# Two graph-attention layers followed by a top-two mixture-of-experts feed-forward layer

A Trainium2 kernel in raw Bass, and a series of changes to it. Each change is traced through the code, then its result is given.

The kernel runs in phases, each with its own `nc.Block()`: edge planning, weights, projection, softmax shift and edge sums for two attention layers, then routing, experts and combination. Inside a block each engine has its own program, and counted semaphores order the engines against one another and each engine against its own earlier results. Node tiles (`NT` = 49) and edge steps (`STEPS` = 208) go through buffers of two or four sets, with the first and last steps unrolled and the middle in a `Fori`. `Done` counts the instructions of an engine that are passed to it and waits for each. `Carrier` is a small `tensor_tensor` on `kp.cell` placed after a group of waits; Vector uses columns 0 and 1 of `kp.cell`, and Pool uses columns 2 and 3.

## The inputs

The reference program's inputs, by name, type and shape:

~~~text
x: float32 [6250, 256]
src: int32 [200000]
dst: int32 [200000]
L0_gnn_W1: float32 [256, 256]
L0_gnn_att_src1: float32 [4, 64]
L0_gnn_att_dst1: float32 [4, 64]
L0_gnn_b1: float32 [256]
L0_gnn_W2: float32 [256, 256]
L0_gnn_att_src2: float32 [1, 256]
L0_gnn_att_dst2: float32 [1, 256]
L0_gnn_b2: float32 [256]
L0_ffn_gate_w: float32 [256, 8]
L0_ffn_gate_b: float32 [8]
L0_ffn_W1: float32 [8, 256, 512]
L0_ffn_b1: float32 [8, 512]
L0_ffn_W2: float32 [8, 512, 256]
L0_ffn_b2: float32 [8, 256]
~~~

## The kernel

This version passes the check below. Parts that the changes do not touch are left out, as marked.

~~~python
import concourse.bass as bass
from concourse import mybir
from contextlib import ExitStack
F32 = mybir.dt.float32
I32 = mybir.dt.int32
U32 = mybir.dt.uint32
ALU = mybir.AluOpType
ACT = mybir.ActivationFunctionType
AX = mybir.AxisListType
RMAX = bass.bass_isa.ReduceOp.max
P = 128
N = 6250
E = 200000
D = 256
HEADS = 4
HID = 512
EXPERTS = 8
NT = -(-N // P)
LAST = N - (NT - 1) * P
W = 256
G = W // P
WINDOWS = -(-E // W)
WROWS = -(-WINDOWS // 16) * 16
STEP_ITEMS = 4
ST = STEP_ITEMS * G
STEPS = -(-(WINDOWS + NT - 1) // (2 * STEP_ITEMS)) * 2
ITEMS = STEPS * STEP_ITEMS
BLOCKS = -(-ITEMS // P)
NOWHERE = 8191
SLOPE = 0.2
SAFE_SPREAD = 16.0
BIG = 1.0e30
SLOT_TILES = (2 * N + EXPERTS * (P - 1)) // P
SLOT_TILES += SLOT_TILES % 2
SLOTS = SLOT_TILES * P
class Done:
    def __init__(self, eng, sem, base=0):
        self.eng, self.sem, self.base, self.n = eng, sem, base, 0
    def then_wait(self, instruction, carrier=None, before=0):
        self.n += 1
        instruction.then_inc(self.sem, 1)
        self.eng.wait_ge(self.sem, self.base + self.n)
        if carrier is not None:
            carrier.after_waits(before)
class Carrier:
    def __init__(self, eng, vector_or_gpsimd, cell, sem):
        self.eng, self.ops, self.cell, self.sem = eng, vector_or_gpsimd, cell, sem
    def after_waits(self, before):
        if not number(before) or before > 0:
            self.eng.wait_ge(self.sem, before)
        self.ops.tensor_tensor(self.cell[:, 1:2], self.cell[:, 0:1], self.cell[:, 0:1], ALU.add).then_inc(self.sem, 1)
def steps(eng, count, body, ways=2):
    for step in range(ways):
        body(step, step, 0)
    tail = count - ways - count % ways
    with eng.Fori(1, tail // ways) as turn:
        for way in range(ways):
            body(turn * ways + way, way, turn)
    for step in range(tail, count):
        body(step, step % ways, step // ways)
def number(step):
    return isinstance(step, int)
def early(step):
    return number(step) and step < 2
def build(nc, x, src, dst, w1, a_src1, a_dst1, b1, w2, a_src2, a_dst2, b2,
          gate_w, gate_b, fw1, fb1, fw2, fb2, out):
    with ExitStack() as ctx:
        keep = Buffers(nc, ctx)
        k = keep.sb
        keep.ident = k("ident", [P, P], F32)
        keep.ones = k("ones", [P, P], F32)
        keep.cell = k("cell", [P, 4], F32)
        keep.col = k("col", [P, P], F32)
        keep.bank = [ctx.enter_context(nc.psum_tensor(f"bank{n}", [P, 512], F32)) for n in range(8)]
        keep.acc = k("acc", [P, NT + 1, D + HEADS], F32)
        dram = lambda name, shape, dt: nc.dram_tensor(name, shape, dt, kind="Internal").ap()
        keep.src_win = dram("src_windows", [WROWS, W], I32)
        keep.dst_win = dram("dst_windows", [WROWS, W], I32)
        keep.tile_row = dram("tile_row", [BLOCKS, P], I32)
        keep.table = [dram("table1", [NT * P, D + HEADS], F32), dram("table2", [NT * P, D + 1], F32)]
        keep.mid = dram("mid_x", [NT * P, D], F32)
        keep.sent = dram("sent", [SLOTS, D], F32)
        keep.back = dram("back", [SLOTS, D], F32)
        keep.expert_row = dram("expert_row", [1, P], I32)
        with ExitStack() as edge_ctx:
# ... lines 86 to 94 left out
            weights_phase(nc, keep, eb, 1, w1, a_src1, a_dst1, HEADS)
            project_phase(nc, keep, eb, 1, HEADS, x, None)
            shift_phase(nc, keep, eb, 1, HEADS)
            edge_phase(nc, keep, eb, 1, HEADS)
            weights_phase(nc, keep, eb, 2, w2, a_src2, a_dst2, 1)
            project_phase(nc, keep, eb, 2, 1, None, b1)
            shift_phase(nc, keep, eb, 2, 1)
            edge_phase(nc, keep, eb, 2, 1, clear=keep.sent)
# ... lines 103 to 118 left out
class Buffers:
    def __init__(self, nc, ctx, sems=None):
        self.nc, self.ctx = nc, ctx
        self.sems = [] if sems is None else sems
    def within(self, ctx):
        return Buffers(self.nc, ctx, self.sems)
    def sb(self, name, shape, dt):
        return self.ctx.enter_context(self.nc.sbuf_tensor(name, shape, dt))
    def sem(self, name):
        self.sems.append(self.nc.alloc_semaphore(name=name))
        return self.sems[-1]
# ... lines 130 to 133 left out
def plan_phase(nc, kp, eb, src, dst):
    main = E // W
    rest = E - main * W
    with ExitStack() as ctx:
# ... lines 138 to 175 left out
        with nc.Block() as block:
            @block.gpsimd
            def _(pool):
                done = Done(pool, pool_done)
                done.then_wait(nc.gpsimd.memset(kp.ident[:, :], 0.0))
                nc.gpsimd.affine_select(out=kp.ident[:, :], in_=kp.ident[:, :], compare_op=ALU.not_equal, fill=1.0,
                                        base=0, pattern=[[-1, P]], channel_multiplier=1).then_inc(const_done, 1)
                nc.gpsimd.iota(kp.col[:, :], [[1, P]], base=0, channel_multiplier=0,
                               allow_small_or_imprecise_dtypes=True).then_inc(const_done, 1)
                nc.gpsimd.iota(low[:, :], [[P, NT + 1]], base=0, channel_multiplier=0,
                               allow_small_or_imprecise_dtypes=True).then_inc(const_done, 1)
                nc.gpsimd.iota(item[:, :], [[P, BLOCKS]], base=0, channel_multiplier=1,
                               allow_small_or_imprecise_dtypes=True).then_inc(const_done, 1)
                pool.wait_ge(win_ready, 1)
                for blk in range(BLOCKS):
                    if blk >= 2:
                        pool.wait_ge(val_ready, 2 * (blk - 1))
                    for n, table in enumerate((kp.src_win, kp.dst_win)):
                        pool.indirect_dma_start(raw[:, blk % 2, n, :], None, table,
                                                bass.IndirectOffsetOnAxis(win_i[:, blk:blk + 1], 0)).then_inc(
                                                    raw_in[blk % 2], 16)
# ... lines 197 to 222 left out
            def _(dve):
# ... lines 224 to 226 left out
                nc.vector.memset(zero[:, :], 0.0)
                nc.vector.memset(kp.cell[:, :], 0.0)
                nc.vector.memset(eb.du[:, NT, :], 0.0)
                nc.vector.memset(kp.acc[:, NT, :], 0.0)
# ... lines 231 to 259 left out
                for blk in range(BLOCKS):
# ... lines 261 to 264 left out
                    nc.vector.tensor_scalar(val[:, blk % 2, 1, :], raw[:, blk % 2, 1, :], low_of[:, blk:blk + 1],
                                            None, ALU.subtract).then_inc(val_ready, 1)
            @block.tensor
            def _(pe):
                pe.wait_ge(count_ready, 1)
                nc.tensor.matmul(kp.bank[0][:, 0:NT + 1], kp.ones[0:rows, :], count[:, :], start=True, stop=True
                                 ).then_inc(c_ready, 1)
                for blk in range(BLOCKS):
                    pe.wait_ge(val_ready, 2 * (blk + 1))
                    if blk >= 2:
                        pe.wait_ge(stored, 4 * (blk - 1))
                    for n in range(2):
                        for g in range(G):
                            last = nc.tensor.transpose(kp.bank[1 + 2 * (blk % 2) + n][:, g * P:(g + 1) * P],
                                                       val[:, blk % 2, n, g * P:(g + 1) * P], kp.ident[:, :])
                    last.then_inc(turned, 1)
            @block.scalar
            def _(act):
                for blk in range(BLOCKS):
                    act.wait_ge(turned, blk + 1)
                    few = min(P, ITEMS - blk * P)
                    for n, dest in enumerate((eb.src_idx, eb.dst_loc)):
                        for g in range(G):
                            nc.scalar.copy(dest[:, blk * P:blk * P + few, g],
                                           kp.bank[1 + 2 * (blk % 2) + n][:, g * P:g * P + few]).then_inc(stored, 1)
                act.wait_ge(stored, 4 * BLOCKS)
# ... lines 291 to 305 left out
            def _(sp):
                for c in range(2):
                    sp.dma_start(eb.wx[:, c, 0:D], w[c * P:(c + 1) * P, :]).then_inc(w_in, 16)
                sp.wait_ge(zeroed, 1)
                with nc.allow_non_contiguous_dma(reason="one column of attention weights per head"):
                    for n, vec in enumerate((a_src, a_dst)):
                        for h in range(heads):
                            for r0 in range(h * per, (h + 1) * per, min(per, P)):
                                c, p0, m = r0 // P, r0 % P, min(per, P)
                                sp.dma_start(a[p0:p0 + m, c, n * heads + h:n * heads + h + 1],
                                             vec[h:h + 1, r0 - h * per:r0 - h * per + m].rearrange("o m -> m o")
                                             ).then_inc(a_in, 16)
            @block.vector
            def _(dve):
                nc.vector.memset(a[:, :, :], 0.0).then_inc(zeroed, 1)
                dve.wait_ge(turned, 1)
                for c in range(2):
                    last = nc.vector.tensor_copy(wt[:, c, :], kp.bank[c][:, 0:D])
                last.then_inc(wt_ready, 1)
                dve.wait_ge(product, 1)
                for c in range(2):
                    last = nc.vector.tensor_copy(eb.wx[:, c, D:D + 2 * heads], kp.bank[2 + c][:, 0:2 * heads])
                last.then_inc(copied, 1)
                dve.wait_ge(copied, 1)
            @block.tensor
            def _(pe):
                pe.wait_ge(w_in, 32)
                for c in range(2):
                    for o in range(2):
                        last = nc.tensor.transpose(kp.bank[o][:, c * P:(c + 1) * P], eb.wx[:, c, o * P:(o + 1) * P],
                                                   kp.ident[:, :])
                last.then_inc(turned, 1)
                pe.wait_ge(wt_ready, 1)
                pe.wait_ge(a_in, 16 * 2 * heads * max(1, per // P))
                for c in range(2):
                    for o in range(2):
                        last = nc.tensor.matmul(kp.bank[2 + c][:, 0:2 * heads], wt[:, o, c * P:(c + 1) * P],
                                                a[:, o, :], start=(o == 0), stop=(o == 1))
                last.then_inc(product, 1)
def project_phase(nc, kp, eb, layer, heads, x, bias):
    table = kp.table[layer - 1]
    R = D + heads
    C = D + 2 * heads
    OWN = 3 if layer == 1 else 5
    with ExitStack() as ctx:
        b = kp.within(ctx)
        xt = b.sb(f"xt_{layer}", [P, 2, D], F32)
        y = b.sb(f"y_{layer}", [P, 2, D], F32)
        yt = b.sb(f"yt_{layer}", [P, 2, D], F32)
        st = b.sb(f"st_{layer}", [P, 6], F32)
        mv = b.sb(f"mv_{layer}", [P, 2], F32)
        rs = b.sb(f"rs_{layer}", [P, HEADS], F32)
# ... lines 358 to 376 left out
        with nc.Block() as block:
            @block.sync
            def _(sp):
                if bias is not None:
                    sp.dma_start(bias_b[:, :], bias.unsqueeze(0).to_broadcast([P, D])).then_inc(bias_in, 16)
                def load(t, j, pair):
                    if not early(t):
                        sp.wait_ge(y_ready, t - 1)
                    few = LAST if number(t) and t == NT - 1 else P
                    if few < P:
                        sp.dma_start(xt[0:few, j, :], x[t * P:t * P + few, :]).then_inc(x_in[j], 16)
                    else:
                        sp.dma_start(xt[:, j, :], x[bass.ds(t * P, P), :]).then_inc(x_in[j], 16)
                if layer == 1:
                    sp.wait_ge(xt_zeroed, 1)
                    steps(sp, NT, load)
            @block.gpsimd
            def _(pool):
                def store(t, j, pair):
                    pool.wait_ge(kept, t + 1)
                    pool.dma_start(table[bass.ds(t * P, P), :], kp.acc[:, t, 0:R]).then_inc(table_out, 16)
                steps(pool, NT, store)
                pool.wait_ge(table_out, 16 * NT)
            @block.vector
            def _(dve):
                done = Done(dve, dve_done)
                met = Carrier(dve, nc.vector, kp.cell[:, 0:2], b.sem(f"norm_waits_met_{layer}"))
                def norm(t, j, pair):
                    done.base, done.n = t * OWN, 0
                    dve.wait_ge(x_in[j], (pair + 1) * 16)
                    done.then_wait(nc.vector.bn_stats(st[:, :], xt[:, j, :]), carrier=met, before=t)
                    done.then_wait(nc.vector.bn_aggr(mv[:, :], st[:, :]))
                    nc.vector.tensor_single_scalar(rs[:, 0:1], mv[:, 1:2], 1e-5, ALU.add).then_inc(var_ready, 1)
                    dve.wait_ge(std_ready, t + 1)
                    done.then_wait(nc.vector.reciprocal(rs[:, 1:2], rs[:, 1:2]))
                    if not early(t):
                        dve.wait_ge(turned, t - 1)
                    last = nc.vector.tensor_scalar(y[:, j, :], xt[:, j, :], mv[:, 0:1], rs[:, 1:2],
                                                   ALU.subtract, ALU.mult)
                    last.then_inc(y_ready, 1)
                def finish(t, j, pair):
                    done.base, done.n = t * OWN, 0
                    a = kp.acc[:, t, 0:D].rearrange("p (h f) -> p h f", h=HEADS)
                    o = xt[:, j, :]
                    done.then_wait(nc.vector.tensor_scalar(rs[:, :], kp.acc[:, t, D:D + HEADS], 1e-16, None, ALU.add))
                    done.then_wait(nc.vector.reciprocal(rs[:, :], rs[:, :]))
                    done.then_wait(nc.vector.tensor_tensor(
# ... lines 424 to 438 left out
                if layer == 1:
                    nc.vector.memset(xt[:, :, :], 0.0).then_inc(xt_zeroed, 1)
                else:
                    dve.wait_ge(bias_in, 16)
                make(0, 0, 0)
                make(1, 1, 0)
                keep(0, 0, 0)
                with dve.Fori(1, NT // 2) as pair:
                    make(pair * 2, 0, pair)
                    keep(pair * 2 - 1, 1, pair - 1)
# ... lines 449 to 456 left out
            def _(pe):
                def turn_tile(t, j):
                    pe.wait_ge(y_ready, t + 1)
                    if not early(t):
                        pe.wait_ge(yt_ready, t - 1)
                    for c in range(2):
                        last = nc.tensor.transpose(turn[j][:, c * P:(c + 1) * P], y[:, j, c * P:(c + 1) * P],
                                                   kp.ident[:, :])
                    last.then_inc(turned, 1)
                def multiply(t, j):
                    pe.wait_ge(yt_ready, t + 1)
                    if not early(t):
                        pe.wait_ge(copied, t - 1)
                    for c in range(2):
                        last = nc.tensor.matmul(prod[j][:, 0:C], yt[:, j, c * P:(c + 1) * P], eb.wx[:, c, 0:C],
                                                start=(c == 0), stop=(c == 1))
                    last.then_inc(product, 1)
                turn_tile(0, 0)
                turn_tile(1, 1)
                multiply(0, 0)
                with pe.Fori(1, NT // 2) as pair:
                    turn_tile(pair * 2, 0)
                    multiply(pair * 2 - 1, 1)
                    turn_tile(pair * 2 + 1, 1)
                    multiply(pair * 2, 0)
                turn_tile(NT - 1, 0)
                multiply(NT - 2, 1)
                multiply(NT - 1, 0)
            @block.scalar
            def _(act):
                def copy_turned(t, j, pair):
                    if layer == 1:
                        act.wait_ge(var_ready, t + 1)
                        nc.scalar.activation(rs[:, 1:2], rs[:, 0:1], ACT.Sqrt).then_inc(std_ready, 1)
                    if layer == 2:
                        act.wait_ge(neg_ready, t + 1)
                        nc.scalar.activation(neg[:, j, :], neg[:, j, :], ACT.Exp).then_inc(exp_ready, 1)
                    act.wait_ge(turned, t + 1)
                    if not early(t):
                        act.wait_ge(product, t - 1)
                    nc.scalar.copy(yt[:, j, :], turn[j][:, 0:D]).then_inc(yt_ready, 1)
                steps(act, NT, copy_turned)
def shift_phase(nc, kp, eb, layer, heads):
    H = heads
    R = D + H
    with ExitStack() as ctx:
# ... lines 503 to 523 left out
        turned = b.sem(f"slow_turned_{layer}")
        taken = b.sem(f"slow_taken_{layer}")
        arg_ready = b.sem(f"self_arg_ready_{layer}")
        ws_ready = b.sem(f"self_weight_ready_{layer}")
        s_all = eb.sd[:, :, 0:H]
        d_all = eb.sd[:, :, H:2 * H]
        with nc.Block() as block:
            @block.gpsimd
            def _(pool):
                pool.wait_ge(ends_ready, 1)
                nc.gpsimd.partition_all_reduce(all_ends[:, 0:2 * H], ends[:, 0:2 * H], P, RMAX
                                               ).then_inc(all_ready, 1)
                pool.wait_ge(wide_ready, 1)
                is_wide = pool.value_load(wide[0:1, 0:1], min_val=0, max_val=1)
                met = Carrier(pool, nc.gpsimd, kp.cell[:, 2:4], b.sem(f"slow_waits_met_{layer}"))
                with pool.If(is_wide > 0):
                    with pool.Fori(0, ITEMS) as i:
                        pool.wait_ge(idx_ready, i + 1)
                        met.after_waits(i)
                        for g in range(G):
                            pool.indirect_dma_start(row[:, g, :], None, kp.table[layer - 1],
                                                    bass.IndirectOffsetOnAxis(idx[:, g:g + 1], 0)).then_inc(row_in, 16)
            @block.scalar
            def _(act):
                act.wait_ge(wide_ready, 1)
                is_wide = act.value_load(wide[0:1, 0:1], min_val=0, max_val=1)
                with act.If(is_wide > 0):
                    with act.Fori(0, ITEMS) as i:
                        act.wait_ge(taken, i)
                        nc.scalar.copy(idx[:, :], eb.src_idx[:, i, :]).then_inc(idx_ready, 1)
                act.wait_ge(arg_ready, 1)
                nc.scalar.activation(ws[:, :, 0:H], z[:, :, 0:H], ACT.Exp).then_inc(ws_ready, 1)
            @block.tensor
            def _(pe):
                pe.wait_ge(wide_ready, 1)
                is_wide = pe.value_load(wide[0:1, 0:1], min_val=0, max_val=1)
                with pe.If(is_wide > 0):
                    with pe.Fori(0, ITEMS) as i:
                        pe.wait_ge(cand_ready, i + 1)
                        for g in range(G):
                            for h in range(H):
                                last = nc.tensor.transpose(kp.bank[g][:, h * P:(h + 1) * P], cand[:, g, h, :],
                                                           kp.ident[:, :])
                        last.then_inc(turned, 1)
            @block.vector
            def _(dve):
# ... lines 570 to 584 left out
                with dve.If(is_wide > 0):
# ... lines 586 to 588 left out
                    with dve.Fori(0, ITEMS) as i:
# ... lines 590 to 597 left out
                        for g in range(G):
                            for h in range(H):
                                last = nc.vector.tensor_scalar(cand[:, g, h, :], pen[:, g, :],
                                                               row[:, g, D + h:D + h + 1], None, ALU.add)
                        last.then_inc(cand_ready, 1)
                        dve.wait_ge(turned, i + 1)
                        for g in range(G):
                            last = nc.vector.tensor_reduce(
                                best[:, g * H:(g + 1) * H],
                                kp.bank[g][:, 0:H * P].rearrange("p (h e) -> p h e", h=H), AX.X, ALU.max)
                            slow.then_wait(last)
                        for g in range(1, G):
                            slow.then_wait(nc.vector.tensor_tensor(best[:, 0:H], best[:, 0:H],
                                                                   best[:, g * H:(g + 1) * H], ALU.max))
                        nc.vector.tensor_tensor(eb.seg[:, t, 0:H], eb.seg[:, t, 0:H], best[:, 0:H], ALU.max
                                                ).then_inc(taken, 1)
                        dve.wait_ge(taken, i + 1)
                dve.wait_ge(dve_done, done.n)
                done.then_wait(nc.vector.tensor_copy(eb.du[:, 0:NT, 0:H], d_all))
                done.then_wait(nc.vector.tensor_tensor(z[:, :, 0:H], eb.seg[:, 0:NT, 0:H], d_all, ALU.add))
                done.then_wait(nc.vector.scalar_tensor_tensor(eb.du[:, 0:NT, H:2 * H], z[:, :, 0:H], SLOPE,
                                                              z[:, :, 0:H], ALU.mult, ALU.max))
                done.then_wait(nc.vector.tensor_tensor(z[:, :, 0:H], s_all, d_all, ALU.add))
                done.then_wait(nc.vector.scalar_tensor_tensor(z[:, :, 0:H], z[:, :, 0:H], SLOPE, z[:, :, 0:H],
                                                              ALU.mult, ALU.max))
                done.then_wait(nc.vector.tensor_tensor(z[:, :, 0:H], z[:, :, 0:H], eb.du[:, 0:NT, H:2 * H],
                                                       ALU.subtract))
                nc.vector.tensor_single_scalar(z[:, :, 0:H], z[:, :, 0:H], 0.0, ALU.min).then_inc(arg_ready, 1)
                dve.wait_ge(ws_ready, 1)
# ... lines 627 to 630 left out
def edge_phase(nc, kp, eb, layer, heads, clear=None):
    H = heads
    R = D + H
    table = kp.table[layer - 1]
    SETS = 4
    with ExitStack() as ctx:
# ... lines 637 to 658 left out
        zeros_ready = b.sem(f"zeros_ready_{layer}")
        sent_zeroed = b.sem(f"sent_zeroed_{layer}")
        with nc.Block() as block:
            if clear is not None:
                @block.sync
                def _(sp):
                    sp.wait_ge(zeros_ready, 1)
                    sp.dma_start(clear.rearrange("(n p) d -> p n d", p=P),
                                 zeros[:, :].unsqueeze(1).to_broadcast([P, SLOT_TILES, D])).then_inc(sent_zeroed, 16)
                    sp.wait_ge(sent_zeroed, 16)
            @block.gpsimd
            def _(pool):
                met = Carrier(pool, nc.gpsimd, kp.cell[:, 2:4], b.sem(f"gather_waits_met_{layer}"))
                def gather(s, way, turn):
                    pool.wait_ge(idx_ready, s + 1)
                    if not number(s) or s >= SETS:
                        pool.wait_ge(summed, s - SETS + 1)
                    met.after_waits(s)
                    for n in range(ST):
                        pool.indirect_dma_start(rows[:, way, n, 0:R], None, table,
                                                bass.IndirectOffsetOnAxis(idx[:, way, n:n + 1], 0)).then_inc(
                                                    rows_in[way], 16)
                steps(pool, STEPS, gather, SETS)
            @block.scalar
            def _(act):
                def stage(s, way, turn):
                    if not number(s) or s >= SETS:
                        act.wait_ge(rows_in[way], turn * (16 * ST))
                    nc.scalar.copy(idx[:, way, :], eb.src_idx[:, bass.ds(s * STEP_ITEMS, STEP_ITEMS), :]
                                   ).then_inc(idx_ready, 1)
# ... lines 689 to 700 left out
                def step(s, way, turn):
                    if not number(s) or s + 2 < STEPS:
                        stage(s + 2, (way + 2) % SETS, turn + (way + 2) // SETS)
                    if not number(s) or s + 1 < STEPS:
                        copy_hit(s + 1, (way + 1) % 2)
                    weigh(s, way, turn)
# ... lines 707 to 711 left out
            def _(pe):
                def turn_hit(s, par):
                    pe.wait_ge(hit_ready, s + 1)
                    if not number(s) or s >= 1:
                        pe.wait_ge(hit_t_ready, s * 2)
                    for n in range(ST):
# ... lines 718 to 732 left out
                def sum_rows(s, way):
                    pe.wait_ge(scaled, s + 1)
                    if not number(s) or s >= 1:
                        pe.wait_ge(added, s * STEP_ITEMS)
                    for m in range(STEP_ITEMS):
# ... lines 738 to 742 left out
                def step(s, way, turn):
                    more = not number(s) or s + 1 < STEPS
                    if more:
                        turn_hit(s + 1, (way + 1) % 2)
# ... lines 747 to 753 left out
            def _(dve):
# ... lines 755 to 785 left out
                def step(s, way, turn):
                    make_arg(s, way, turn)
                    if not number(s) or s >= 1:
                        add_sums(s - 1)
                    if not number(s) or s + 1 < STEPS:
                        make_hit(s + 1, (way + 1) % 2)
                    scale_rows(s, way)
# ... lines 793 to 797 left out
def route_norm_phase(nc, kp, fb, x, b2, gate_w, fw1, fw2, fb1, fb2):
    OWN = 6
    with ExitStack() as ctx:
        b = kp.within(ctx)
        xt = b.sb("mid_xt", [P, 2, D], F32)
        y = b.sb("mid_y", [P, 2, D], F32)
        yt = b.sb("mid_yt", [P, 2, D], F32)
        st = b.sb("mid_st", [P, 6], F32)
        mv = b.sb("mid_mv", [P, 2], F32)
        rs = b.sb("mid_rs", [P, 3], F32)
# ... lines 808 to 823 left out
        with nc.Block() as block:
            @block.sync
            def _(sp):
                sp.dma_start(bias_b[:, :], b2.unsqueeze(0).to_broadcast([P, D])).then_inc(small_in, 16)
                with nc.allow_non_contiguous_dma(reason="gate weights, 8 columns"):
                    sp.dma_start(gate[:, :, :], gate_w.rearrange("(c p) e -> p c e", p=P)).then_inc(small_in, 16)
                sp.wait_ge(zeroed, 1)
                def load(t, j, pair):
                    if not early(t):
                        sp.wait_ge(mid_out[j], pair * 16)
                        sp.wait_ge(y_ready, t - 1)
                    if number(t) and t == NT - 1:
                        sp.dma_start(xt[0:LAST, j, :], x[t * P:N, :]).then_inc(x_in[j], 16)
                    else:
                        sp.dma_start(xt[:, j, :], x[bass.ds(t * P, P), :]).then_inc(x_in[j], 16)
                steps(sp, NT, load)
            @block.gpsimd
            def _(pool):
                def store(t, j, pair):
                    pool.wait_ge(mid_ready, t + 1)
                    pool.dma_start(kp.mid[bass.ds(t * P, P), :], xt[:, j, :]).then_inc(mid_out[j], 16)
                steps(pool, NT, store)
                for j in range(2):
                    pool.wait_ge(mid_out[j], 16 * ((NT + 1 - j) // 2))
            @block.vector
            def _(dve):
                done = Done(dve, dve_done)
                met = Carrier(dve, nc.vector, kp.cell[:, 0:2], b.sem("mid_waits_met"))
                def make(t, j, pair):
                    done.base, done.n = t * OWN, 0
                    o = xt[:, j, :]
                    done.then_wait(nc.vector.tensor_scalar(rs[:, 0:1], kp.acc[:, t, D:D + 1], 1e-16, None, ALU.add))
                    done.then_wait(nc.vector.reciprocal(rs[:, 0:1], rs[:, 0:1]))
                    dve.wait_ge(x_in[j], (pair + 1) * 16)
                    if not early(t):
                        dve.wait_ge(y_kept, t - 1)
                        dve.wait_ge(turned, t - 1)
                    done.then_wait(nc.vector.scalar_tensor_tensor(y[:, j, :], kp.acc[:, t, 0:D], rs[:, 0:1],
                                                                  bias_b[:, :], ALU.mult, ALU.add))
                    nc.vector.tensor_tensor(o, o, y[:, j, :], ALU.add).then_inc(mid_ready, 1)
                    dve.wait_ge(mid_ready, t + 1)
                    done.then_wait(nc.vector.bn_stats(st[:, :], o), carrier=met, before=t)
                    done.then_wait(nc.vector.bn_aggr(mv[:, :], st[:, :]))
                    nc.vector.tensor_single_scalar(rs[:, 1:2], mv[:, 1:2], 1e-5, ALU.add).then_inc(var_ready, 1)
                    dve.wait_ge(std_ready, t + 1)
                    done.then_wait(nc.vector.reciprocal(rs[:, 2:3], rs[:, 2:3]))
                    nc.vector.tensor_scalar(y[:, j, :], o, mv[:, 0:1], rs[:, 2:3], ALU.subtract, ALU.mult
                                            ).then_inc(y_ready, 1)
                def keep(t, j):
                    dve.wait_ge(product, t + 1)
                    nc.vector.tensor_single_scalar(fb.logits[:, t, :], kp.bank[2 + j][:, 0:EXPERTS], 1.0, ALU.mult
                                                   ).then_inc(kept, 1)
                nc.vector.memset(xt[:, :, :], 0.0).then_inc(zeroed, 1)
                dve.wait_ge(small_in, 32)
                make(0, 0, 0)
                make(1, 1, 0)
                keep(0, 0)
                with dve.Fori(1, NT // 2) as pair:
                    make(pair * 2, 0, pair)
                    keep(pair * 2 - 1, 1)
# ... lines 884 to 890 left out
            def _(pe):
                def turn_tile(t, j):
                    pe.wait_ge(y_ready, t + 1)
                    if not early(t):
                        pe.wait_ge(yt_ready, t - 1)
                    for c in range(2):
                        last = nc.tensor.transpose(kp.bank[j][:, c * P:(c + 1) * P], y[:, j, c * P:(c + 1) * P],
                                                   kp.ident[:, :])
                    last.then_inc(turned, 1)
                def multiply(t, j):
                    pe.wait_ge(yt_ready, t + 1)
                    if not early(t):
                        pe.wait_ge(kept, t - 1)
                    for c in range(2):
                        last = nc.tensor.matmul(kp.bank[2 + j][:, 0:EXPERTS], yt[:, j, c * P:(c + 1) * P],
                                                gate[:, c, :], start=(c == 0), stop=(c == 1))
                    last.then_inc(product, 1)
                pe.wait_ge(small_in, 32)
                turn_tile(0, 0)
                turn_tile(1, 1)
                multiply(0, 0)
                with pe.Fori(1, NT // 2) as pair:
                    turn_tile(pair * 2, 0)
                    multiply(pair * 2 - 1, 1)
                    turn_tile(pair * 2 + 1, 1)
                    multiply(pair * 2, 0)
                turn_tile(NT - 1, 0)
                multiply(NT - 2, 1)
                multiply(NT - 1, 0)
            @block.scalar
            def _(act):
# ... lines 922 to 937 left out
def route_phase(nc, kp, fb, gate_b):
    X = EXPERTS
    with ExitStack() as ctx:
# ... lines 941 to 969 left out
        with nc.Block() as block:
            @block.sync
            def _(sp):
                sp.dma_start(gb[:, :], gate_b.unsqueeze(0).to_broadcast([P, X])).then_inc(gb_in, 16)
            @block.gpsimd
            def _(pool):
                nc.gpsimd.iota(down[:, :], [[-1, X]], base=X, channel_multiplier=0,
                               allow_small_or_imprecise_dtypes=True).then_inc(const_done, 1)
                nc.gpsimd.iota(node[:, :], [[0, 1]], base=0, channel_multiplier=1,
                               allow_small_or_imprecise_dtypes=True).then_inc(const_done, 1)
                nc.gpsimd.affine_select(out=lower[:, :], in_=kp.ones[:, :], compare_op=ALU.is_gt, fill=0.0,
                                        base=0, pattern=[[1, P]], channel_multiplier=-1).then_inc(const_done, 1)
                pool.wait_ge(slots_ready, 1)
                for t in range(NT):
                    few = LAST if t == NT - 1 else P
                    for a in range(2):
                        pool.indirect_dma_start(kp.sent, bass.IndirectOffsetOnAxis(fb.slot[0:few, a, t:t + 1], 0),
                                                kp.acc[0:few, t, 0:D], None).then_inc(tokens_sent, 16)
                pool.wait_ge(tokens_sent, 16 * 2 * NT)
            @block.scalar
            def _(act):
                act.wait_ge(arg_ready, 1)
                nc.scalar.activation(prob[:, :, :], tmp[:, :, :], ACT.Exp).then_inc(exp_ready, 1)
            @block.tensor
            def _(pe):
                pe.wait_ge(sel_ready, 1)
                pe.wait_ge(const_done, 3)
                sel = tmp[:, :, :].rearrange("p t e -> p (t e)")
                nc.tensor.matmul(kp.bank[0][:, 0:NT * X], lower[:, :], sel, start=True, stop=True)
                nc.tensor.matmul(kp.bank[1][:, 0:NT * X], kp.ones[:, :], sel, start=True, stop=True
                                 ).then_inc(ranked, 1)
            @block.vector
            def _(dve):
# ... lines 1003 to 1025 left out
                done.then_wait(tt(tmp[:, :, :], one[:, 0, :, :], one[:, 1, :, :], ALU.add))
                done.then_wait(ts(node[:, :], node[:, :], float(LAST), None, ALU.is_lt))
                ts(tmp[:, NT - 1, :], tmp[:, NT - 1, :], node[:, 0:1], None, ALU.mult).then_inc(sel_ready, 1)
                dve.wait_ge(ranked, 1)
                done.then_wait(nc.vector.tensor_copy(tot[:, :, :].rearrange("p t e -> p (t e)"),
                                                     kp.bank[1][:, 0:NT * X]))
                for e in range(X):
                    done.then_wait(nc.vector.tensor_tensor_scan(cum[:, :, e], tot[:, :, e], zero[:, :], 0.0,
                                                                ALU.add, ALU.add))
                done.then_wait(ts(n_f[:, :], cum[:, NT - 1, :], float(P - 1), None, ALU.add))
                done.then_wait(nc.vector.tensor_copy(n_i[:, :], n_f[:, :]))
                done.then_wait(ts(n_s[:, :], n_i[:, :], 7, None, ALU.arith_shift_right))
                done.then_wait(nc.vector.tensor_copy(n_f[:, :], n_s[:, :]))
                done.then_wait(nc.vector.tensor_tensor_scan(last_tile[:, :], n_f[:, :], zero[:, 0:X], 0.0,
                                                            ALU.add, ALU.add))
                done.then_wait(tt(base[:, :], last_tile[:, :], n_f[:, :], ALU.subtract))
                done.then_wait(ts(base[:, :], base[:, :], float(P), None, ALU.mult))
                done.then_wait(tt(cum[:, :, :], cum[:, :, :], tot[:, :, :], ALU.subtract))
                done.then_wait(tt(cum[:, :, :], cum[:, :, :], over_t(base[:, :]), ALU.add))
# ... lines 1045 to 1052 left out
                done.then_wait(nc.vector.tensor_reduce(exp_f[:, :], past[:, :, :], AX.X, ALU.add))
                done.then_wait(ts(exp_f[:, :], exp_f[:, :], float(X - 1), None, ALU.min))
                done.then_wait(nc.vector.tensor_copy(fb.expert_of[:, :], exp_f[:, :]))
def expert_phase(nc, kp, fb):
    HC = HID // P
    with ExitStack() as ctx:
# ... lines 1059 to 1075 left out
        T = SLOT_TILES
        with nc.Block() as block:
            @block.sync
            def _(sp):
                def load(k, j, pair):
                    if not early(k):
                        sp.wait_ge(x_turned, k - 1)
                    sp.dma_start(xe[:, j, :], kp.sent[bass.ds(k * P, P), :]).then_inc(x_in[j], 16)
                steps(sp, T, load)
            @block.gpsimd
            def _(pool):
                def store(k, j, pair):
                    pool.wait_ge(y_ready, k + 1)
                    pool.dma_start(kp.back[bass.ds(k * P, P), :], ye[:, j, :]).then_inc(y_out[j], 16)
                steps(pool, T, store)
                for j in range(2):
                    pool.wait_ge(y_out[j], 16 * (T // 2))
            @block.tensor
            def _(pe):
# ... lines 1095 to 1134 left out
                def step(k, j, pair):
                    if not number(k) or k + 1 < T:
                        up(k + 1, 1 - j, pair + j)
                    if not number(k) or k + 2 < T:
                        turn_x(k + 2, j, pair + 1)
                    turn_h(k, j, pair)
# ... lines 1141 to 1178 left out
            def _(act):
                def copy_x(k, j):
                    act.wait_ge(x_turned, k + 1)
                    if not early(k):
                        act.wait_ge(up_done, k - 1)
                    nc.scalar.copy(xet[:, j, :], kp.bank[j][:, 0:D]).then_inc(xet_ready, 1)
                def gelu(k, j):
                    act.wait_ge(hid_ready, k + 1)
                    nc.scalar.activation(hid[:, j, :], hid[:, j, :], ACT.Gelu).then_inc(gelu_ready, 1)
                copy_x(0, 0)
                copy_x(1, 1)
                def step(k, j, pair):
                    gelu(k, j)
                    if not number(k) or k + 2 < T:
                        copy_x(k + 2, j)
                steps(act, T, step)
def combine_phase(nc, kp, fb, out):
    with ExitStack() as ctx:
        b = kp.within(ctx)
        SETS = 4
# ... lines 1199 to 1209 left out
            def _(pool):
                for t in range(NT):
                    j = t % SETS
                    if t >= SETS:
                        pool.wait_ge(ready, t - SETS + 1)
                    for a in range(2):
                        pool.indirect_dma_start(got[0:few(t), j, a, :], None, kp.back,
                                                bass.IndirectOffsetOnAxis(fb.slot[0:few(t), a, t:t + 1], 0)
                                                ).then_inc(got_in[j], 16)
            @block.sync
            def _(sp):
                def load(t, j, turn):
                    if not number(t) or t >= SETS:
                        sp.wait_ge(stored[j], turn * 16)
                    sp.dma_start(mid[0:few(t), j, :], kp.mid[at(t, few(t)), :]).then_inc(mid_in[j], 16)
                steps(sp, NT, load, SETS)
            @block.scalar
            def _(act):
                def store(t, j, turn):
                    act.wait_ge(ready, t + 1)
                    act.dma_start(out[at(t, few(t)), :], mid[0:few(t), j, :]).then_inc(stored[j], 16)
                steps(act, NT, store, SETS)
                for j in range(SETS):
                    act.wait_ge(stored[j], 16 * ((NT + SETS - 1 - j) // SETS))
# ... lines 1234 to 1248 left out
_INS = ['x', 'src', 'dst', 'L0_gnn_W1', 'L0_gnn_att_src1', 'L0_gnn_att_dst1', 'L0_gnn_b1', 'L0_gnn_W2',
        'L0_gnn_att_src2', 'L0_gnn_att_dst2', 'L0_gnn_b2', 'L0_ffn_gate_w', 'L0_ffn_gate_b', 'L0_ffn_W1',
        'L0_ffn_b1', 'L0_ffn_W2', 'L0_ffn_b2']
def kernel(**inputs):
# ... lines 1253 to 1258 left out
    for name in _INS:
        a = _np.ascontiguousarray(inputs[name])
        arrays[f"in_{name}"] = a
        args.append(nc.dram_tensor(f"in_{name}", a.shape, _mybir.dt.from_np(a.dtype), kind="ExternalInput").ap())
    args.append(nc.dram_tensor("out_0", (N, D), _mybir.dt.float32, kind="ExternalOutput").ap())
# ... lines 1264 to 1267 left out
~~~

## The check

Each version is built for the chip and then run in the instruction-level simulator with its race detector on. The run must end, and the outputs must be finite and agree with the reference within bounds. A version can fail by a data race (a PSUM bank conflict among them), a semaphore race, a deadlock, NaN or inf, wrong values, a read of memory that it has not written, or a refusal by the build. The simulator fills memory that was never written with NaN and refuses most reads of bytes that still belong to an earlier tile.

## Change 1, to the kernel above

~~~diff
--- before.py
+++ after.py
@@ -404,7 +404,7 @@
                 def norm(t, j, pair):
                     done.base, done.n = t * OWN, 0
                     dve.wait_ge(x_in[j], (pair + 1) * 16)
-                    done.then_wait(nc.vector.bn_stats(st[:, :], xt[:, j, :]), carrier=met, before=t)
+                    done.then_wait(nc.vector.bn_stats(st[:, :], xt[:, j, :]), carrier=met)
                     done.then_wait(nc.vector.bn_aggr(mv[:, :], st[:, :]))
                     nc.vector.tensor_single_scalar(rs[:, 0:1], mv[:, 1:2], 1e-5, ALU.add).then_inc(var_ready, 1)
                     dve.wait_ge(std_ready, t + 1)
~~~

The change calls `done.then_wait` after `bn_stats` in `norm` without `before=t`, so the carrier issues its `tensor_tensor` on `kp.cell` and still increments `norm_waits_met` but no longer waits on it. Two things are to be checked: whether successive carrier writes of `kp.cell[:, 1:2]` stay ordered by the remaining waits in `norm`, and whether every increment of `norm_waits_met` is legal with no wait on that semaphore.

The default `before=0` reaches `after_waits`, where `number(0)` is true and `0 > 0` is false, so no wait is emitted. The carrier of tile `t` reads `kp.cell[:, 0:1]` and writes `kp.cell[:, 1:2]`. Behind it on Vector stands `done.then_wait(nc.vector.bn_aggr(mv[:, :], st[:, :]))`, which with `OWN` = 3 waits for `dve_done` at 3t+2; the `reciprocal` then waits for 3t+3. The VectorE page of the Trainium skill says that the pipe is flushed after each op and that a semaphore or one intervening op removes the hazard that remains. Between the carriers of two tiles lie `bn_aggr`, `reciprocal` and both their waits, so the writes of column 1 follow one another. No carrier writes column 0.

`norm_waits_met` is incremented by this carrier alone, on Vector, by 1 per tile, 49 in all. No line waits on it, so no threshold can be met too early or missed. Its increments hold up no engine; `x_in`, `dve_done`, `std_ready` and `turned` still pace the loop.

Verdict: it passes the check.

Result: the version passed the check.

## Change 2, to the kernel above

~~~diff
--- before.py
+++ after.py
@@ -537,9 +537,10 @@
                 is_wide = pool.value_load(wide[0:1, 0:1], min_val=0, max_val=1)
                 met = Carrier(pool, nc.gpsimd, kp.cell[:, 2:4], b.sem(f"slow_waits_met_{layer}"))
                 with pool.If(is_wide > 0):
+                    met.after_waits(0)
                     with pool.Fori(0, ITEMS) as i:
                         pool.wait_ge(idx_ready, i + 1)
-                        met.after_waits(i)
+                        met.after_waits(i + 1)
                         for g in range(G):
                             pool.indirect_dma_start(row[:, g, :], None, kp.table[layer - 1],
                                                     bass.IndirectOffsetOnAxis(idx[:, g:g + 1], 0)).then_inc(row_in, 16)
~~~

The change issues one carrier instruction ahead of the gather loop in `shift_phase` and makes turn `i` wait for `slow_waits_met` at `i + 1` instead of `i`. Two things are to be checked: whether `slow_waits_met` reaches `i + 1` from carriers issued before that wait in every turn, and whether all writes of `kp.cell[:, 3:4]`, the first included, are ordered one after another.

`met.after_waits(0)` is called with an integer 0, so it emits no wait and its `tensor_tensor` adds 1 to `slow_waits_met`. Each loop turn then adds 1 more. Before the wait of turn `i`, Pool has issued 1 + i carriers, and the wait asks for `i + 1`. With `ITEMS` = 832 the last turn, `i` = 831, asks for 832 and 832 carriers precede it. None of them lies behind the wait that counts it, so every turn's wait is met. When `is_wide` is 0, Pool skips the new carrier together with the loop, and no wait on this semaphore runs.

The new carrier writes `kp.cell[:, 3:4]` first. It is the first carrier in this `nc.Block()`, and the earlier writers of the column, such as `nc.vector.memset(kp.cell[:, :], 0.0)`, belong to earlier blocks. Turn 0 waits for 1, which is the completion of that carrier. Turn `i` waits for the completion of all `i + 1` carriers issued so far before it writes. The threshold equals the number issued, so no two writes of the column overlap.

Verdict: it passes the check.

Result: the version passed the check.

## Change 3, on top of change 1

~~~diff
--- before.py
+++ after.py
@@ -36,19 +36,17 @@
 class Done:
     def __init__(self, eng, sem, base=0):
         self.eng, self.sem, self.base, self.n = eng, sem, base, 0
-    def then_wait(self, instruction, carrier=None, before=0):
+    def then_wait(self, instruction, carrier=None):
         self.n += 1
         instruction.then_inc(self.sem, 1)
         self.eng.wait_ge(self.sem, self.base + self.n)
         if carrier is not None:
-            carrier.after_waits(before)
+            carrier.after_waits()
 class Carrier:
-    def __init__(self, eng, vector_or_gpsimd, cell, sem):
-        self.eng, self.ops, self.cell, self.sem = eng, vector_or_gpsimd, cell, sem
-    def after_waits(self, before):
-        if not number(before) or before > 0:
-            self.eng.wait_ge(self.sem, before)
-        self.ops.tensor_tensor(self.cell[:, 1:2], self.cell[:, 0:1], self.cell[:, 0:1], ALU.add).then_inc(self.sem, 1)
+    def __init__(self, engine, cell):
+        self.engine, self.cell = engine, cell
+    def after_waits(self):
+        self.engine.tensor_tensor(self.cell, self.cell, self.cell, ALU.add)
 def steps(eng, count, body, ways=2):
     for step in range(ways):
         body(step, step, 0)
@@ -69,7 +67,7 @@
         k = keep.sb
         keep.ident = k("ident", [P, P], F32)
         keep.ones = k("ones", [P, P], F32)
-        keep.cell = k("cell", [P, 4], F32)
+        keep.cell = k("cell", [P, 2], F32)
         keep.col = k("col", [P, P], F32)
         keep.bank = [ctx.enter_context(nc.psum_tensor(f"bank{n}", [P, 512], F32)) for n in range(8)]
         keep.acc = k("acc", [P, NT + 1, D + HEADS], F32)
@@ -400,7 +398,7 @@
             @block.vector
             def _(dve):
                 done = Done(dve, dve_done)
-                met = Carrier(dve, nc.vector, kp.cell[:, 0:2], b.sem(f"norm_waits_met_{layer}"))
+                met = Carrier(nc.vector, kp.cell[:, 0:1])
                 def norm(t, j, pair):
                     done.base, done.n = t * OWN, 0
                     dve.wait_ge(x_in[j], (pair + 1) * 16)
@@ -535,11 +533,11 @@
                                                ).then_inc(all_ready, 1)
                 pool.wait_ge(wide_ready, 1)
                 is_wide = pool.value_load(wide[0:1, 0:1], min_val=0, max_val=1)
-                met = Carrier(pool, nc.gpsimd, kp.cell[:, 2:4], b.sem(f"slow_waits_met_{layer}"))
+                met = Carrier(nc.gpsimd, kp.cell[:, 1:2])
                 with pool.If(is_wide > 0):
                     with pool.Fori(0, ITEMS) as i:
                         pool.wait_ge(idx_ready, i + 1)
-                        met.after_waits(i)
+                        met.after_waits()
                         for g in range(G):
                             pool.indirect_dma_start(row[:, g, :], None, kp.table[layer - 1],
                                                     bass.IndirectOffsetOnAxis(idx[:, g:g + 1], 0)).then_inc(row_in, 16)
@@ -668,12 +666,12 @@
                     sp.wait_ge(sent_zeroed, 16)
             @block.gpsimd
             def _(pool):
-                met = Carrier(pool, nc.gpsimd, kp.cell[:, 2:4], b.sem(f"gather_waits_met_{layer}"))
+                met = Carrier(nc.gpsimd, kp.cell[:, 1:2])
                 def gather(s, way, turn):
                     pool.wait_ge(idx_ready, s + 1)
                     if not number(s) or s >= SETS:
                         pool.wait_ge(summed, s - SETS + 1)
-                    met.after_waits(s)
+                    met.after_waits()
                     for n in range(ST):
                         pool.indirect_dma_start(rows[:, way, n, 0:R], None, table,
                                                 bass.IndirectOffsetOnAxis(idx[:, way, n:n + 1], 0)).then_inc(
@@ -848,7 +846,7 @@
             @block.vector
             def _(dve):
                 done = Done(dve, dve_done)
-                met = Carrier(dve, nc.vector, kp.cell[:, 0:2], b.sem("mid_waits_met"))
+                met = Carrier(nc.vector, kp.cell[:, 0:1])
                 def make(t, j, pair):
                     done.base, done.n = t * OWN, 0
                     o = xt[:, j, :]
@@ -862,7 +860,7 @@
                                                                   bias_b[:, :], ALU.mult, ALU.add))
                     nc.vector.tensor_tensor(o, o, y[:, j, :], ALU.add).then_inc(mid_ready, 1)
                     dve.wait_ge(mid_ready, t + 1)
-                    done.then_wait(nc.vector.bn_stats(st[:, :], o), carrier=met, before=t)
+                    done.then_wait(nc.vector.bn_stats(st[:, :], o), carrier=met)
                     done.then_wait(nc.vector.bn_aggr(mv[:, :], st[:, :]))
                     nc.vector.tensor_single_scalar(rs[:, 1:2], mv[:, 1:2], 1e-5, ALU.add).then_inc(var_ready, 1)
                     dve.wait_ge(std_ready, t + 1)
~~~

The change removes the semaphore from `Carrier` and makes each carrier add a single column of `kp.cell` to itself in place, one column per engine. Two things are to be checked: whether consecutive carriers in `gather` and the slow loop are ordered in their reads and writes of `kp.cell[:, 1:2]`, and whether the waits in `norm` and `make` order those on `kp.cell[:, 0:1]`.

`gather` runs its first `SETS` = 4 steps with integer `s`. Step 0 waits for `idx_ready` at 1, and its carrier reads and writes `kp.cell[:, 1:2]` and increments nothing. Step 1 waits for `idx_ready` at 2 and skips `summed`, since 1 < 4. `idx_ready` counts Scalar's copies in `stage`, which for `s` < 4 emits no wait. Both copies can be done before Pool's first carrier runs. The GPSIMD page of the Trainium skill says that completion gates only what waits on an instruction's semaphore and does not hold back the next Pool instruction. Step 1's carrier thus reads a column that step 0's carrier wrote, with no line ordering the two. The slow loop lies under `pool.If(is_wide > 0)`; `gather` has no such condition.

On `kp.cell[:, 0:1]` every Vector carrier in `norm` and `make` is followed by `bn_aggr` under `done.then_wait`, so that column is ordered. Pool's column holds 0.0, and adding it to itself leaves 0.0 in either order, so a chip would not be harmed. The race detector still finds a data race.

Verdict: it fails with a data race.

Result: the version failed with a data race.

~~~text
RaceCondition: Single-core race (core 0)
READ(cell) without proper synchronization with prior op WRITE(cell) which is Pool instruction #77, but this READ is only synchronized with Pool instructions through #75.
Prior Instruction I-951 :  PL TensorTensor wait:S[idx_ready_1]>=1 out=[dt.float32@cell_set+1:[[2, 128], [1, 1]]] in=[dt.float32@cell_set+1:[[2, 128], [1, 1]], dt.float32@cell_set+1:[[2, 128], [1, 1]]] op=AluOpType.add 
Current Instruction I-977 :  PL TensorTensor wait:S[idx_ready_1]>=2 out=[dt.float32@cell_set+1:[[2, 128], [1, 1]]] in=[dt.float32@cell_set+1:[[2, 128], [1, 1]], dt.float32@cell_set+1:[[2, 128], [1, 1]]] op=AluOpType.add 
~~~

## Change 4, to the kernel above

~~~diff
--- before.py
+++ after.py
@@ -474,7 +474,11 @@
                 turn_tile(0, 0)
                 turn_tile(1, 1)
                 multiply(0, 0)
-                with pe.Fori(1, NT // 2) as pair:
+                turn_tile(2, 0)
+                multiply(1, 1)
+                turn_tile(3, 1)
+                multiply(2, 0)
+                with pe.Fori(2, NT // 2) as pair:
                     turn_tile(pair * 2, 0)
                     multiply(pair * 2 - 1, 1)
                     turn_tile(pair * 2 + 1, 1)
~~~

The change unrolls the first turn of the TensorE loop in `project_phase` into four calls with integer tile numbers and starts the `Fori` at 2. Two things are to be checked: whether the waits on `yt_ready` and `copied` in the unrolled calls still protect `turn[j]` and `prod[j]`, and whether every tile is turned and multiplied once, in the order that the counts of `turned` and `product` assume.

The unrolled calls pass the integers 2, 1, 3 and 2, the values that `pair` = 1 gave the loop body. `turn_tile(2, 0)` overwrites `turn[0]` after `yt_ready` at 1, which is Scalar's copy of tile 0. `turn_tile(3, 1)` overwrites `turn[1]` after `yt_ready` at 2, the copy of tile 1. `multiply(1, 1)` is the first use of `prod[1]`; `early(1)` drops the wait, which in the loop asked for `copied` at 0 and is always met. `multiply(2, 0)` reuses `prod[0]` and waits for `copied` at 1, the loop's threshold `t - 1`. The waits for `y_ready` at 3 and 4 and for `yt_ready` at 2 and 3 are emitted too.

`NT // 2` is 24, so `pair` now runs from 2 to 23. Tiles are turned 0, 1, 2, 3, then 4 to 47 in the loop, then 48: 49 increments of `turned` in rising order. Products are 0, 1, 2, then 3 to 46 in the loop, then 47 and 48: 49 increments of `product`. A wait of `t + 1` on either count still means tile `t`.

Verdict: it passes the check.

Result: the version passed the check.
